# Transformer encoder layer and causal decoder with cross-attention and relative biases

A Trainium2 kernel in Tile, and a series of changes to it. Each change is traced through the code, then its result is given.

The kernel runs three blocks one after another: an encoder over 77 context rows, causal self-attention over 2048 decoder rows for each of two batches, and cross-attention with a feed-forward layer. TensorE does the matmuls and transposes into PSUM, VectorE and ScalarE evacuate them and compute biases, maxima and exponentials, GpSimd computes the inverse standard deviations and adds bias rows to the residuals, and the sync queue issues the loads and stores. The decoder works in steps of 512 rows; self-attention runs `values` one head pair behind `scores`, and `finish` one 128-row tile behind. Results of the self-attention block pass through the DRAM tiles `y1` to the last block. Every on-chip tile belongs to a pool tag with a fixed number of slots, and the generated waits on those tiles order the engines.

## The inputs

The reference program's inputs, by name, type and shape:

~~~text
x: float32 [2, 2048, 512]
ctx_1024: float32 [2, 77, 512]
L0_xattn_enc_in_w: float32 [1536, 512]
L0_xattn_enc_in_b: float32 [1536]
L0_xattn_enc_out_w: float32 [512, 512]
L0_xattn_enc_out_b: float32 [512]
L0_xattn_enc_ff1_w: float32 [2048, 512]
L0_xattn_enc_ff1_b: float32 [2048]
L0_xattn_enc_ff2_w: float32 [512, 2048]
L0_xattn_enc_ff2_b: float32 [512]
L0_xattn_enc_n1_s: float32 [512]
L0_xattn_enc_n1_b: float32 [512]
L0_xattn_enc_n2_s: float32 [512]
L0_xattn_enc_n2_b: float32 [512]
L0_xattn_enc_rel: float32 [256, 16]
L0_xattn_dec_sa_in_w: float32 [1536, 512]
L0_xattn_dec_sa_in_b: float32 [1536]
L0_xattn_dec_sa_out_w: float32 [512, 512]
L0_xattn_dec_sa_out_b: float32 [512]
L0_xattn_dec_ca_in_w: float32 [1536, 512]
L0_xattn_dec_ca_in_b: float32 [1536]
L0_xattn_dec_ca_out_w: float32 [512, 512]
L0_xattn_dec_ca_out_b: float32 [512]
L0_xattn_dec_ff1_w: float32 [2048, 512]
L0_xattn_dec_ff1_b: float32 [2048]
L0_xattn_dec_ff2_w: float32 [512, 2048]
L0_xattn_dec_ff2_b: float32 [512]
L0_xattn_dec_n1_s: float32 [512]
L0_xattn_dec_n1_b: float32 [512]
L0_xattn_dec_n2_s: float32 [512]
L0_xattn_dec_n2_b: float32 [512]
L0_xattn_dec_n3_s: float32 [512]
L0_xattn_dec_n3_b: float32 [512]
L0_xattn_dec_rel_self: float32 [256, 16]
L0_xattn_dec_rel_cross: float32 [256, 16]
~~~

## The kernel

This version passes the check below.

~~~python
import math
from contextlib import ExitStack
import concourse.bass as bass
import concourse.tile as tile
from concourse import mybir
from concourse.bass import ts
from concourse.masks import make_identity
from concourse._compat import with_exitstack
F32 = mybir.dt.float32
AF = mybir.ActivationFunctionType
ALU = mybir.AluOpType
AX = mybir.AxisListType
PSUM = bass.MemoryType.PSUM
DRAM = bass.MemoryType.DRAM
P = 128
B, T, S, D = 2, 2048, 77, 512
H, HD, DFF = 16, 32, 2048
NC = D // P
NF = DFF // P
HC = P // HD
MB = 512
NMB = T // MB
TB = MB // P
EPS = 1e-6
SCALE = 1.0 / math.sqrt(HD)
NEG = -1e30
LOWEST = -3.0e38
GH = 2
_VECS = [
    ("enc_n1_s", D), ("enc_n1_b", D), ("enc_n2_s", D), ("enc_n2_b", D),
    ("dec_n1_s", D), ("dec_n1_b", D), ("dec_n2_s", D), ("dec_n2_b", D),
    ("dec_n3_s", D), ("dec_n3_b", D),
    ("enc_in_b", 3 * D), ("dec_sa_in_b", 3 * D), ("dec_ca_in_b", 3 * D),
    ("enc_ff1_b", DFF), ("dec_ff1_b", DFF),
]
_COL, NVEC = {}, 0
for _n, _w in _VECS:
    _COL[_n] = NVEC
    NVEC += _w // P
_ROWS = ["enc_bv", "enc_out_b", "enc_ff2_b", "sa_bv", "dec_sa_out_b", "ca_bv", "dec_ca_out_b", "dec_ff2_b"]
LT = 384
RB = 32
NREL = 2 * P - 1
@with_exitstack
def tile_encoder_decoder(ctx: ExitStack, tc: tile.TileContext, ins, out):
    nc = tc.nc
    x, src = ins["x"], ins["ctx_1024"]
    out_rows = out.rearrange("b (m t p) d -> b m p t d", p=P, t=TB)
    x_rows = x.rearrange("b (m t p) d -> b m p t d", p=P, t=TB)
    def wchunk(name, c0, n=D):
        return ins[name][:, c0 : c0 + n].rearrange("(c p) o -> p c o", p=P)
    const = ctx.enter_context(tc.tile_pool(name="const", bufs=1))
    dram = ctx.enter_context(tc.tile_pool(name="dram", bufs=1, space=DRAM))
    ident = const.tile([P, P], F32, name="ident")
    make_identity(nc, ident)
    mhalf = const.tile([P, TB], F32, name="mhalf")
    nc.gpsimd.memset(mhalf, -0.5)
    vecs = const.tile([P, NVEC], F32, name="vecs")
    nc.sync.dma_start(vecs, ins["vecs"])
    ckT = const.tile([P, NC, B * S], F32, name="ckT")
    cv = const.tile([S, B, D], F32, name="cv")
    def vec(name, i):
        c = _COL[name] + i
        return vecs[:, c : c + 1]
    def bcast_row(pool, name):
        t = pool.tile([P, D], F32, name=f"row_{name}", tag=f"row_{name}")
        i = _ROWS.index(name)
        nc.sync.dma_start(t, ins["rows"][i : i + 1, :].to_broadcast([P, D]))
        return t
    tz = []
    with tc.tile_pool(name="rel", bufs=1) as rp:
        rel = rp.tile([H, 3, NREL], F32, name="rel")
        nc.sync.dma_start(rel, ins["rel"].rearrange("m h u -> h m u"))
        v = rp.tile([H, 3, LT], F32, name="v")
        nc.vector.memset(v, 0.0)
        for m in range(3):
            nc.vector.tensor_scalar(
                v[:, m, P : P + NREL], rel[:, m, :], rel[:, m, 0:1], None, ALU.subtract
            )
        nc.vector.memset(v[:, 1, 2 * P : LT], NEG)
        for m in range(3):
            z = dram.tile([H, RB + 1, LT], F32, name=f"tz{m}", tag=f"tz{m}")
            nc.sync.dma_start(z[:, :RB, :], v[:, m : m + 1, :].to_broadcast([H, RB, LT]))
            tz.append(z)
    def bias_tile(dst, m, nq, nk, off):
        flat = tz[m].rearrange("h b t -> h (b t)")
        for r0 in range(0, nq, RB):
            n = min(RB, nq - r0)
            o = off - r0
            skew = flat[:, o : o + RB * (LT - 1)].rearrange("h (b u) -> b h u", u=LT - 1)
            nc.sync.dma_start(dst[r0 : r0 + n], skew[:n, :, :nk])
    def layernorm(sb, sm, xs, npart):
        n = len(xs)
        st = sm.tile([P, TB, 6], F32, name="bnst", tag="bnst")
        mv = sm.tile([P, TB, 2], F32, name="bnmv", tag="bnmv")
        for i, xi in enumerate(xs):
            nc.vector.bn_stats(st[:npart, i, :], xi)
            nc.vector.bn_aggr(mv[:npart, i, :], st[:npart, i, :])
        ve = sm.tile([P, TB], F32, name="ve", tag="ve")
        nc.vector.tensor_scalar_add(ve[:npart, :n], mv[:npart, :n, 1], EPS)
        rs = sm.tile([P, TB], F32, name="rstd", tag="rstd")
        nc.gpsimd.tensor_tensor(rs[:npart, :n], ve[:npart, :n], mhalf[:npart, :n], ALU.pow)
        for i, xi in enumerate(xs):
            xn = sb.tile([P, D], F32, name="xn", tag="xn", bufs=2)[:npart]
            nc.vector.tensor_scalar(
                xn, xi, mv[:npart, i, 0:1], rs[:npart, i : i + 1], ALU.subtract, ALU.mult
            )
            yield i, xn
    def transposed(ps, tag, xn, npart, dst, scale=None, bias=None):
        pt = ps.tile([P, NC, P], F32, name="pt_" + tag, tag=tag)
        for c in range(NC):
            nc.tensor.transpose(pt[:, c, :npart], xn[:, ts(c, P)], ident[:npart, :npart])
        if scale is None:
            nc.vector.tensor_copy(dst, pt[:, :, :npart])
            return
        for c in range(NC):
            if c % 2:
                nc.scalar.activation(
                    dst[:, c, :], pt[:, c, :npart], AF.Identity, bias=vec(bias, c), scale=vec(scale, c)
                )
            else:
                nc.vector.tensor_scalar(
                    dst[:, c, :], pt[:, c, :npart], vec(scale, c), vec(bias, c), ALU.mult, ALU.add
                )
    def project(ps, tag, w, xT, n, done, nout=NC):
        for o in range(nout):
            mm = ps.tile([P, MB], F32, name="pr_" + tag, tag=tag)
            for c in range(NC):
                nc.tensor.matmul(
                    mm[:, :n], w[:, c, ts(o, P)], xT[:, c, :n], start=(c == 0), stop=(c == NC - 1)
                )
            done(o, mm[:, :n])
    def rows_of(ps, tag, xT, w, nrow, nch=NC):
        mm = ps.tile([P, D], F32, name="ro_" + tag, tag=tag)
        for c in range(nch):
            nc.tensor.matmul(mm[:nrow, :], xT[:, c, :], w[:, c, :], start=(c == 0), stop=(c == nch - 1))
        return mm[:nrow, :]
    def q_done(dst, name):
        def done(o, mm):
            nc.vector.tensor_scalar(dst[:, o, : mm.shape[1]], mm, vec(name, o), SCALE, ALU.add, ALU.mult)
        return done
    def k_done(dst, name):
        def done(o, mm):
            nc.scalar.activation(dst[:, o, : mm.shape[1]], mm, AF.Identity, bias=vec(name, NC + o))
        return done
    def relu_done(dst, name):
        def done(o, mm, f0=0):
            f = f0 + o
            d = dst[:, f, : mm.shape[1]]
            if f % 2:
                nc.scalar.activation(d, mm, AF.Relu, bias=vec(name, f))
            else:
                nc.vector.tensor_scalar(d, mm, vec(name, f), 0.0, ALU.add, ALU.max)
        return done
    def short_attention(sb, sm, ps, qT, kT, v, nq, bias, dst):
        sc = ps.tile([P, HC, 512], F32, name="sc", tag="sc", bufs=1)
        for g in range(NC):
            for r in range(HC):
                rows = slice(r * HD, (r + 1) * HD)
                nc.tensor.matmul(
                    sc[:nq, r, ts(g, S)], qT[rows, g, :], kT[rows, g, :], start=True, stop=True
                )
        s4 = sc[:nq, :, : NC * S].rearrange("p r (g k) -> p r g k", k=S)
        pr = sb.tile([P, HC, NC, S], F32, name="pr", tag="pr", bufs=2)
        prq = pr[:nq]
        if bias is not None:
            nc.vector.tensor_tensor(prq, s4, bias.rearrange("p (g r) k -> p r g k", r=HC), ALU.add)
            s4 = prq
        mx = sm.tile([P, HC, NC], F32, name="mx4", tag="mx4")
        nc.vector.tensor_reduce(mx[:nq], s4, AX.X, ALU.max)
        wide = [nq, HC, NC, S]
        nc.vector.tensor_tensor(prq, s4, mx[:nq, :, :, None].to_broadcast(wide), ALU.subtract)
        nc.scalar.activation(prq, prq, AF.Exp)
        su = sm.tile([P, HC, NC], F32, name="su4", tag="su4")
        nc.vector.tensor_reduce(su[:nq], prq, AX.X, ALU.add)
        ri = sm.tile([P, HC, NC], F32, name="ri4", tag="ri4")
        nc.vector.reciprocal(ri[:nq], su[:nq])
        nc.gpsimd.tensor_tensor(prq, prq, ri[:nq, :, :, None].to_broadcast(wide), ALU.mult)
        ot = ps.tile([P, NC, P], F32, name="ot", tag="ot", bufs=1)
        for g in range(NC):
            pt = ps.tile([S, HC, P], F32, name="pt", tag="pt", bufs=1)
            for r in range(HC):
                nc.tensor.transpose(pt[:, r, :nq], pr[:nq, r, g, :], ident[:nq, :nq])
            pts = sb.tile([S, HC, P], F32, name="pts", tag="pts", bufs=3)
            if g % 2:
                nc.vector.tensor_copy(pts[:, :, :nq], pt[:, :, :nq])
            else:
                nc.scalar.copy(pts[:, :, :nq], pt[:, :, :nq])
            for r in range(HC):
                h = g * HC + r
                nc.tensor.matmul(
                    ot[r * HD : (r + 1) * HD, g, :nq], v[:, ts(h, HD)], pts[:, r, :nq],
                    start=True, stop=True,
                )
        nc.scalar.copy(dst, ot[:, :, :nq])
    with tc.tile_pool(name="saw", bufs=1) as saw:
        w_sa = saw.tile([P, NC, 3 * D], F32, name="w_sa")
        w_sao = saw.tile([P, NC, D], F32, name="w_sao")
        with (
            tc.tile_pool(name="ew", bufs=6) as ew,
            tc.tile_pool(name="esb", bufs=1) as sb,
            tc.tile_pool(name="esm", bufs=2) as sm,
            tc.tile_pool(name="eps", bufs=2, space=PSUM) as ps,
        ):
            NS = B * S
            def weight(view):
                w = ew.tile([P, NC, D], F32, name="w", tag="w")
                nc.sync.dma_start(w, view)
                return w
            e = sb.tile([S, B, D], F32, name="e")
            nc.sync.dma_start(e, src.rearrange("b s d -> s b d"))
            wq = weight(wchunk("enc_in_wT", 0))
            wk = weight(wchunk("enc_in_wT", D))
            wv = weight(wchunk("enc_in_wT", 2 * D))
            bv = bcast_row(sb, "enc_bv")
            bo = bcast_row(sb, "enc_out_b")
            b2 = bcast_row(sb, "enc_ff2_b")
            cbv = bcast_row(sb, "ca_bv")
            eb = sb.tile([S, H, S], F32, name="eb")
            bias_tile(eb, 0, S, S, 255)
            def normed(n):
                nT = sb.tile([P, NC, NS], F32, name="nT", tag="nT", bufs=2)
                for b, xn in layernorm(sb, sm, [e[:, b, :] for b in range(B)], S):
                    transposed(ps, "mm", xn, S, nT[:, :, ts(b, S)], f"enc_{n}_s", f"enc_{n}_b")
                return nT
            def add_row(row):
                for b in range(B):
                    nc.gpsimd.tensor_tensor(e[:, b, :], e[:, b, :], row[:S], ALU.add)
            def add_back(b, mm):
                nc.vector.tensor_tensor(e[:, b, :], mm, e[:, b, :], ALU.add)
            nT = normed("n1")
            qT = sb.tile([P, NC, NS], F32, name="qT")
            kT = sb.tile([P, NC, NS], F32, name="kT")
            project(ps, "mm", wq, nT, NS, q_done(qT, "enc_in_b"))
            project(ps, "mm", wk, nT, NS, k_done(kT, "enc_in_b"))
            vv = sb.tile([S, B, D], F32, name="vv")
            for b in range(B):
                mm = rows_of(ps, "mm", nT[:, :, ts(b, S)], wv, S)
                nc.vector.tensor_tensor(vv[:, b, :], mm, bv[:S], ALU.add)
            wo = weight(wchunk("enc_out_wT", 0))
            w1 = [weight(wchunk("enc_ff1_wT", i * D)) for i in range(DFF // D)]
            add_row(bo)
            oT = sb.tile([P, NC, NS], F32, name="oT")
            for b in range(B):
                short_attention(
                    sb, sm, ps, qT[:, :, ts(b, S)], kT[:, :, ts(b, S)], vv[:, b, :], S, eb, oT[:, :, ts(b, S)]
                )
                add_back(b, rows_of(ps, "mm", oT[:, :, ts(b, S)], wo, S))
            nT = normed("n2")
            add_row(b2)
            hT = sb.tile([P, NF, NS], F32, name="hT")
            done = relu_done(hT, "enc_ff1_b")
            for i, w in enumerate(w1):
                project(ps, "mm", w, nT, NS, lambda o, mm, i=i: done(o, mm, i * NC))
            w2 = [
                weight(ins["enc_ff2_wT"][i * D : (i + 1) * D, :].rearrange("(c p) o -> p c o", p=P))
                for i in range(DFF // D)
            ]
            mms = [ps.tile([P, D], F32, name=f"ff2_{b}", tag="mm") for b in range(B)]
            for i, w in enumerate(w2):
                for b in range(B):
                    for c in range(NC):
                        nc.tensor.matmul(
                            mms[b][:S, :], hT[:, i * NC + c, ts(b, S)], w[:, c, :],
                            start=(i == 0 and c == 0), stop=(i == len(w2) - 1 and c == NC - 1),
                        )
            for b in range(B):
                add_back(b, mms[b][:S, :])
            wk = weight(wchunk("dec_ca_in_wT", D))
            wv = weight(wchunk("dec_ca_in_wT", 2 * D))
            nc.sync.dma_start(w_sa, wchunk("dec_sa_in_wT", 0, 3 * D))
            nc.sync.dma_start(w_sao, wchunk("dec_sa_out_wT", 0))
            mT = sb.tile([P, NC, NS], F32, name="mT")
            for b in range(B):
                transposed(ps, "mm", e[:, b, :], S, mT[:, :, ts(b, S)])
            project(ps, "mm", wk, mT, NS, k_done(ckT, "dec_ca_in_b"))
            for b in range(B):
                mm = rows_of(ps, "mm", mT[:, :, ts(b, S)], wv, S)
                nc.vector.tensor_tensor(cv[:, b, :], mm, cbv[:S], ALU.add)
        y1 = [
            [dram.tile([P, TB, D], F32, name=f"y1_{b}_{m}", tag=f"y1_{b}_{m}") for m in range(NMB)]
            for b in range(B)
        ]
        with (
            tc.tile_pool(name="ac", bufs=1) as ac,
            tc.tile_pool(name="asb", bufs=1) as sb,
            tc.tile_pool(name="asm", bufs=2) as sm,
            tc.tile_pool(name="aps", bufs=4, space=PSUM) as ps,
        ):
            bias = ac.tile([P, H, 2 * P], F32, name="bias")
            bias_tile(bias, 1, P, 2 * P, 127)
            bv = bcast_row(ac, "sa_bv")
            bo = bcast_row(ac, "dec_sa_out_b")
            heads = ac.tile([H, NC, P], F32, name="heads")
            nc.gpsimd.memset(heads, 1.0)
            flat = heads.rearrange("h g c -> h (g c)")
            nc.gpsimd.affine_select(
                out=flat, in_=flat, compare_op=ALU.is_ge, fill=0.0, base=0,
                pattern=[[1, D]], channel_multiplier=-HD,
            )
            nc.gpsimd.affine_select(
                out=flat, in_=flat, compare_op=ALU.is_ge, fill=0.0, base=HD - 1,
                pattern=[[-1, D]], channel_multiplier=HD,
            )
            kT = ac.tile([P, NC, T], F32, name="kT")
            vv = ac.tile([P, T // P, D], F32, name="vv")
            def new_x(b, m):
                xts = [sb.tile([P, D], F32, name="xt", tag="xt", bufs=6) for _ in range(TB)]
                for t, xt in enumerate(xts):
                    nc.sync.dma_start(xt, x_rows[b, m, :, t, :])
                return xts
            def qkv(m, xts):
                nT = sb.tile([P, NC, MB], F32, name="nT", tag="nT")
                for t, xn in layernorm(sb, sm, xts, P):
                    transposed(ps, "s", xn, P, nT[:, :, ts(t, P)], "dec_n1_s", "dec_n1_b")
                    nc.gpsimd.tensor_tensor(xts[t], xts[t], bo, ALU.add)
                qT = sb.tile([P, NC, MB], F32, name="qT", tag="qT")
                project(ps, "s", w_sa[:, :, 0:D], nT, MB, q_done(qT, "dec_sa_in_b"))
                project(ps, "s", w_sa[:, :, D : 2 * D], nT, MB, k_done(kT[:, :, ts(m, MB)], "dec_sa_in_b"))
                for t in range(TB):
                    mm = rows_of(ps, "s", nT[:, :, ts(t, P)], w_sa[:, :, 2 * D : 3 * D], P)
                    nc.vector.tensor_tensor(vv[:, m * TB + t, :], mm, bv, ALU.add)
                return qT
            def scores(qT, i, h0, sums):
                qc = ts(i % TB, P)
                near = max(0, i - 1) * P
                width = (i + 1) * P
                pieces = [(near, width - near)] + [(k, min(512, near - k)) for k in range(0, near, 512)]
                prs = [sb.tile([P, T], F32, name="p", tag="p", bufs=5) for _ in range(GH)]
                mx = sm.tile([P, GH, 8], F32, name="mx", tag="mx")
                for n, (k0, kn) in enumerate(pieces):
                    for j in range(GH):
                        h = h0 + j
                        rows = slice((h % HC) * HD, (h % HC + 1) * HD)
                        s = ps.tile([P, 512], F32, name="s", tag="s")
                        nc.tensor.matmul(
                            s[:, :kn], qT[rows, h // HC, qc], kT[rows, h // HC, k0 : k0 + kn],
                            start=True, stop=True,
                        )
                        top = mx[:, j, n : n + 1]
                        if n == 0:
                            nc.vector.tensor_tensor_reduce(
                                prs[j][:, k0 : k0 + kn], s[:, :kn], bias[:, h, 2 * P - kn : 2 * P],
                                1.0, LOWEST, ALU.add, ALU.max, accum_out=top,
                            )
                        else:
                            nc.vector.tensor_scalar(
                                prs[j][:, k0 : k0 + kn], s[:, :kn], 1.0, None, ALU.mult, ALU.max,
                                accum_out=top,
                            )
                nm = sm.tile([P, GH], F32, name="nm", tag="nm")
                nc.vector.tensor_reduce(nm, mx[:, :, : len(pieces)], AX.X, ALU.max, negate=True)
                for j in range(GH):
                    nc.scalar.activation(
                        prs[j][:, :width], prs[j][:, :width], AF.Exp, bias=nm[:, j : j + 1],
                        accum_out=sums[:, h0 + j : h0 + j + 1],
                    )
                return prs
            evacuated = [0]
            def values(prs, i, h0, ot):
                nb = i + 1
                for k0 in range(0, nb, 2):
                    kb = min(2, nb - k0)
                    pt = ps.tile([P, 2, GH, P], F32, name="pt", tag="pt", bufs=2)
                    for k in range(kb):
                        for j in range(GH):
                            nc.tensor.transpose(pt[:, k, j, :], prs[j][:, ts(k0 + k, P)], ident)
                    pts = sb.tile([P, 2, GH, P], F32, name="pts", tag="pts", bufs=3)
                    if evacuated[0] % 2:
                        nc.vector.tensor_copy(pts[:, :kb], pt[:, :kb])
                    else:
                        nc.scalar.copy(pts[:, :kb], pt[:, :kb])
                    evacuated[0] += 1
                    for k in range(kb):
                        for j in range(GH):
                            h = h0 + j
                            r = h % HC
                            nc.tensor.matmul(
                                ot[r * HD : (r + 1) * HD, h // HC, :],
                                vv[:, k0 + k, ts(h, HD)], pts[:, k, j, :],
                                start=(k0 + k == 0), stop=(k0 + k == nb - 1),
                            )
            def finish(b, i, xt, ot, sums):
                ri = sm.tile([P, H], F32, name="ri", tag="ri")
                nc.vector.reciprocal(ri, sums)
                rt = ps.tile([P, 512], F32, name="rt", tag="s")
                nc.tensor.matmul(rt[:H, :P], ri, ident, start=True, stop=True)
                riT = sm.tile([H, P], F32, name="riT", tag="riT")
                nc.vector.tensor_copy(riT, rt[:H, :P])
                rb = ps.tile([P, NC, P], F32, name="rb", tag="s")
                for g in range(NC):
                    nc.tensor.matmul(rb[:, g, :], heads[:, g, :], riT, start=True, stop=True)
                oT = sb.tile([P, NC, P], F32, name="oT", tag="oT")
                nc.scalar.copy(oT, rb)
                nc.vector.tensor_tensor(oT, ot, oT, ALU.mult)
                mm = rows_of(ps, "s", oT, w_sao, P)
                t = i % TB
                nc.vector.tensor_tensor(xt, mm, xt, ALU.add)
                nc.sync.dma_start(y1[b][i // TB][:, t, :], xt)
            steps = [(b, m) for b in range(B) for m in range(NMB)]
            xts = new_x(*steps[0])
            last = None
            ended = None
            for n, (b, m) in enumerate(steps):
                cur = xts
                qT = qkv(m, cur)
                if n + 1 < len(steps):
                    xts = new_x(*steps[n + 1])
                for t in range(TB):
                    i = m * TB + t
                    sums = sm.tile([P, H], F32, name="sums", tag="sums")
                    ot = ps.tile([P, NC, P], F32, name="ot", tag="ot", bufs=2)
                    for h0 in range(0, H, GH):
                        prs = scores(qT, i, h0, sums)
                        if last is not None:
                            values(*last)
                        last = (prs, i, h0, ot)
                        if ended is not None and h0 == GH:
                            finish(*ended)
                            ended = None
                    ended = (b, i, cur[t], ot, sums)
                if m == NMB - 1:
                    values(*last)
                    finish(*ended)
                    last = ended = None
    with (
        tc.tile_pool(name="bw", bufs=1) as bw,
        tc.tile_pool(name="bsb", bufs=1) as sb,
        tc.tile_pool(name="bsm", bufs=3) as sm,
        tc.tile_pool(name="bps", bufs=2, space=PSUM) as ps,
    ):
        w_q = bw.tile([P, NC, D], F32, name="w_q")
        w_o = bw.tile([P, NC, D], F32, name="w_o")
        w_1 = bw.tile([P, NC, DFF], F32, name="w_1")
        w_2 = bw.tile([P, NF, D], F32, name="w_2")
        nc.sync.dma_start(w_q, wchunk("dec_ca_in_wT", 0))
        cb = [bw.tile([P, H, S], F32, name=f"cb{i}") for i in range(2)]
        for i in range(2):
            bias_tile(cb[i], 2, P, S, 255 - P * i)
        bo = bcast_row(bw, "dec_ca_out_b")
        b2 = bcast_row(bw, "dec_ff2_b")
        def new_y(b, m):
            ys = [sb.tile([P, D], F32, name="y", tag="y", bufs=10) for _ in range(TB)]
            for t, y in enumerate(ys):
                nc.sync.dma_start(y, y1[b][m][:, t, :])
            return ys
        def normed(ys, n, row):
            nT = sb.tile([P, NC, MB], F32, name="nT", tag="nT", bufs=2)
            for t, xn in layernorm(sb, sm, ys, P):
                transposed(ps, "mm", xn, P, nT[:, :, ts(t, P)], f"dec_{n}_s", f"dec_{n}_b")
                nc.gpsimd.tensor_tensor(ys[t], ys[t], row, ALU.add)
            return nT
        def cross(b, m, ys):
            nT = normed(ys, "n2", bo)
            qT = sb.tile([P, NC, MB], F32, name="qT", tag="qT")
            project(ps, "mm", w_q, nT, MB, q_done(qT, "dec_ca_in_b"))
            oT = sb.tile([P, NC, MB], F32, name="oT", tag="oT")
            for t in range(TB):
                i = m * TB + t
                short_attention(
                    sb, sm, ps, qT[:, :, ts(t, P)], ckT[:, :, ts(b, S)], cv[:, b, :], P,
                    cb[i] if i < 2 else None, oT[:, :, ts(t, P)],
                )
                mm = rows_of(ps, "mm", oT[:, :, ts(t, P)], w_o, P)
                nc.vector.tensor_tensor(ys[t], mm, ys[t], ALU.add)
        def feed_forward(b, m, ys):
            nT = normed(ys, "n3", b2)
            hT = sb.tile([P, NF, MB], F32, name="hT", tag="hT")
            project(ps, "mm", w_1, nT, MB, relu_done(hT, "dec_ff1_b"), nout=NF)
            for t in range(TB):
                mm = rows_of(ps, "mm", hT[:, :, ts(t, P)], w_2, P, nch=NF)
                nc.vector.tensor_tensor(ys[t], mm, ys[t], ALU.add)
                nc.sync.dma_start(out_rows[b, m, :, t, :], ys[t])
        steps = [(b, m) for b in range(B) for m in range(NMB)]
        ys = new_y(*steps[0])
        nc.sync.dma_start(w_o, wchunk("dec_ca_out_wT", 0))
        nc.sync.dma_start(w_1, wchunk("dec_ff1_wT", 0, DFF))
        nc.sync.dma_start(w_2, ins["dec_ff2_wT"].rearrange("(c p) o -> p c o", p=P))
        cross(*steps[0], ys)
        for n, (b, m) in enumerate(steps):
            cur = ys
            if n + 1 < len(steps):
                ys = new_y(*steps[n + 1])
                cross(*steps[n + 1], ys)
            feed_forward(b, m, cur)
def _laid_out(inputs):
    import numpy as np
    g = {k.removeprefix("L0_xattn_"): np.asarray(v) for k, v in inputs.items()}
    arrays = {"x": g["x"], "ctx_1024": g["ctx_1024"]}
    for n in ("enc_in_w", "enc_out_w", "enc_ff1_w", "enc_ff2_w", "dec_sa_in_w", "dec_sa_out_w",
              "dec_ca_in_w", "dec_ca_out_w", "dec_ff1_w", "dec_ff2_w"):
        arrays[n + "T"] = g[n].T
    arrays["vecs"] = np.concatenate([g[n].reshape(-1, P).T for n, _ in _VECS], axis=1)
    values = {"enc_bv": g["enc_in_b"][2 * D :], "sa_bv": g["dec_sa_in_b"][2 * D :], "ca_bv": g["dec_ca_in_b"][2 * D :]}
    arrays["rows"] = np.stack([values[n] if n in values else g[n] for n in _ROWS])
    arrays["rel"] = np.stack(
        [np.concatenate([g[n][P - 1 : 0 : -1], g[n][P:]]).T for n in ("enc_rel", "dec_rel_self", "dec_rel_cross")]
    )
    return {n: np.ascontiguousarray(a) for n, a in arrays.items()}
def kernel(**inputs):
    import concourse.bacc as _bacc
    from concourse.bass_utils import run_bass_kernel_spmd as _run
    nc = _bacc.Bacc("TRN2", target_bir_lowering=False, num_devices=1)
    arrays, ins = {}, {}
    for name, a in _laid_out(inputs).items():
        arrays[f"in_{name}_dram"] = a
        ins[name] = nc.dram_tensor(
            f"in_{name}_dram", a.shape, mybir.dt.from_np(a.dtype), kind="ExternalInput"
        ).ap()
    out = nc.dram_tensor("out_0_dram", (B, T, D), F32, kind="ExternalOutput").ap()
    with tile.TileContext(nc) as tc:
        tile_encoder_decoder(tc, ins, out)
    r = _run(nc, [arrays], core_ids=[0])
    return r.results[0]["out_0_dram"]
~~~

## The check

Each version is built for the chip and then run in the instruction-level simulator with its race detector on. The run must end, and the outputs must be finite and agree with the reference within bounds. A version can fail by a data race (a PSUM bank conflict among them), a semaphore race, a deadlock, NaN or inf, wrong values, a read of memory that it has not written, or a refusal by the build. The simulator fills memory that was never written with NaN and refuses most reads of bytes that still belong to an earlier tile. Tile gives a tile its slot at its first write; tiles of one tag take their slots in the order in which the code first writes them, while other ready work may be reordered; a deadlock over slots is found when the kernel is built.

## Change 1, to the kernel above

~~~diff
--- before.py
+++ after.py
@@ -33,10 +33,10 @@
     ("enc_in_b", 3 * D), ("dec_sa_in_b", 3 * D), ("dec_ca_in_b", 3 * D),
     ("enc_ff1_b", DFF), ("dec_ff1_b", DFF),
 ]
-_COL, NVEC = {}, 0
+_COL = {}
 for _n, _w in _VECS:
-    _COL[_n] = NVEC
-    NVEC += _w // P
+    _COL[_n] = sum(w // P for w in (dict(_VECS[: [x for x, _ in _VECS].index(_n)])).values())
+NVEC = sum(w // P for _, w in _VECS)
 _ROWS = ["enc_bv", "enc_out_b", "enc_ff2_b", "sa_bv", "dec_sa_out_b", "ca_bv", "dec_ca_out_b", "dec_ff2_b"]
 LT = 384
 RB = 32
@@ -89,7 +89,7 @@
             o = off - r0
             skew = flat[:, o : o + RB * (LT - 1)].rearrange("h (b u) -> b h u", u=LT - 1)
             nc.sync.dma_start(dst[r0 : r0 + n], skew[:n, :, :nk])
-    def layernorm(sb, sm, xs, npart):
+    def layernorm(sm, xs, npart, dsts):
         n = len(xs)
         st = sm.tile([P, TB, 6], F32, name="bnst", tag="bnst")
         mv = sm.tile([P, TB, 2], F32, name="bnmv", tag="bnmv")
@@ -101,7 +101,7 @@
         rs = sm.tile([P, TB], F32, name="rstd", tag="rstd")
         nc.gpsimd.tensor_tensor(rs[:npart, :n], ve[:npart, :n], mhalf[:npart, :n], ALU.pow)
         for i, xi in enumerate(xs):
-            xn = sb.tile([P, D], F32, name="xn", tag="xn", bufs=2)[:npart]
+            xn = dsts(i)
             nc.vector.tensor_scalar(
                 xn, xi, mv[:npart, i, 0:1], rs[:npart, i : i + 1], ALU.subtract, ALU.mult
             )
@@ -218,9 +218,11 @@
             cbv = bcast_row(sb, "ca_bv")
             eb = sb.tile([S, H, S], F32, name="eb")
             bias_tile(eb, 0, S, S, 255)
+            def new_xn(i):
+                return sb.tile([S, D], F32, name="xn", tag="xn", bufs=2)
             def normed(n):
                 nT = sb.tile([P, NC, NS], F32, name="nT", tag="nT", bufs=2)
-                for b, xn in layernorm(sb, sm, [e[:, b, :] for b in range(B)], S):
+                for b, xn in layernorm(sm, [e[:, b, :] for b in range(B)], S, new_xn):
                     transposed(ps, "mm", xn, S, nT[:, :, ts(b, S)], f"enc_{n}_s", f"enc_{n}_b")
                 return nT
             def add_row(row):
@@ -311,7 +313,8 @@
                 return xts
             def qkv(m, xts):
                 nT = sb.tile([P, NC, MB], F32, name="nT", tag="nT")
-                for t, xn in layernorm(sb, sm, xts, P):
+                new = lambda i: sb.tile([P, D], F32, name="xn", tag="xn", bufs=2)
+                for t, xn in layernorm(sm, xts, P, new):
                     transposed(ps, "s", xn, P, nT[:, :, ts(t, P)], "dec_n1_s", "dec_n1_b")
                     nc.gpsimd.tensor_tensor(xts[t], xts[t], bo, ALU.add)
                 qT = sb.tile([P, NC, MB], F32, name="qT", tag="qT")
@@ -440,18 +443,18 @@
         bo = bcast_row(bw, "dec_ca_out_b")
         b2 = bcast_row(bw, "dec_ff2_b")
         def new_y(b, m):
-            ys = [sb.tile([P, D], F32, name="y", tag="y", bufs=10) for _ in range(TB)]
-            for t, y in enumerate(ys):
-                nc.sync.dma_start(y, y1[b][m][:, t, :])
-            return ys
-        def normed(ys, n, row):
+            y = sb.tile([P, TB, D], F32, name="y", tag="y", bufs=3)
+            nc.sync.dma_start(y, y1[b][m])
+            return y
+        def normed(y, n, row):
             nT = sb.tile([P, NC, MB], F32, name="nT", tag="nT", bufs=2)
-            for t, xn in layernorm(sb, sm, ys, P):
+            new = lambda i: sb.tile([P, D], F32, name="xn", tag="xn", bufs=2)
+            for t, xn in layernorm(sm, [y[:, t, :] for t in range(TB)], P, new):
                 transposed(ps, "mm", xn, P, nT[:, :, ts(t, P)], f"dec_{n}_s", f"dec_{n}_b")
-                nc.gpsimd.tensor_tensor(ys[t], ys[t], row, ALU.add)
+                nc.gpsimd.tensor_tensor(y[:, t, :], y[:, t, :], row, ALU.add)
             return nT
-        def cross(b, m, ys):
-            nT = normed(ys, "n2", bo)
+        def cross(b, m, y):
+            nT = normed(y, "n2", bo)
             qT = sb.tile([P, NC, MB], F32, name="qT", tag="qT")
             project(ps, "mm", w_q, nT, MB, q_done(qT, "dec_ca_in_b"))
             oT = sb.tile([P, NC, MB], F32, name="oT", tag="oT")
@@ -462,26 +465,26 @@
                     cb[i] if i < 2 else None, oT[:, :, ts(t, P)],
                 )
                 mm = rows_of(ps, "mm", oT[:, :, ts(t, P)], w_o, P)
-                nc.vector.tensor_tensor(ys[t], mm, ys[t], ALU.add)
-        def feed_forward(b, m, ys):
-            nT = normed(ys, "n3", b2)
+                nc.vector.tensor_tensor(y[:, t, :], mm, y[:, t, :], ALU.add)
+        def feed_forward(b, m, y):
+            nT = normed(y, "n3", b2)
             hT = sb.tile([P, NF, MB], F32, name="hT", tag="hT")
             project(ps, "mm", w_1, nT, MB, relu_done(hT, "dec_ff1_b"), nout=NF)
             for t in range(TB):
                 mm = rows_of(ps, "mm", hT[:, :, ts(t, P)], w_2, P, nch=NF)
-                nc.vector.tensor_tensor(ys[t], mm, ys[t], ALU.add)
-                nc.sync.dma_start(out_rows[b, m, :, t, :], ys[t])
+                nc.vector.tensor_tensor(y[:, t, :], mm, y[:, t, :], ALU.add)
+                nc.sync.dma_start(out_rows[b, m, :, t, :], y[:, t, :])
         steps = [(b, m) for b in range(B) for m in range(NMB)]
-        ys = new_y(*steps[0])
+        y = new_y(*steps[0])
         nc.sync.dma_start(w_o, wchunk("dec_ca_out_wT", 0))
         nc.sync.dma_start(w_1, wchunk("dec_ff1_wT", 0, DFF))
         nc.sync.dma_start(w_2, ins["dec_ff2_wT"].rearrange("(c p) o -> p c o", p=P))
-        cross(*steps[0], ys)
+        cross(*steps[0], y)
         for n, (b, m) in enumerate(steps):
-            cur = ys
+            cur = y
             if n + 1 < len(steps):
-                ys = new_y(*steps[n + 1])
-                cross(*steps[n + 1], ys)
+                y = new_y(*steps[n + 1])
+                cross(*steps[n + 1], y)
             feed_forward(b, m, cur)
 def _laid_out(inputs):
     import numpy as np
~~~

This change computes `_COL` and `NVEC` as sums, gives `layernorm` a `dsts` callback for `xn`, and makes `y` one `[P, TB, D]` tile with three slots. Two things are to be checked: whether every `y` slot is free of its earlier step's accesses before `new_y` reloads it, and whether the pools of the last block fit in SBUF together with `const`.

`new_y` takes one `y` tile of a three-slot tag and fills it with a single load of `y1[b][m]`. In trip `n` the load for step `n + 1` takes the slot of step `n - 2`, whose last access, `nc.sync.dma_start(out_rows[b, m, :, t, :], y[:, t, :])` with `t` = 3, stands in `feed_forward` two trips earlier. Steps `n` and `n - 1` hold the other two slots, so each reload waits only for accesses that the code has already issued. The slots turn without overlap.

`const` holds 512 + 32 + 448 + 2464 + 4096 = 7552 bytes per partition, and `bw` holds 2 × 8192 + 2 × 32768 + 2 × 4928 + 2 × 2048 = 95872. The Trainium skill, page "SBUF — State Buffer", puts the usable space at about 208 KiB, or 212992 bytes, which leaves at most 109568. `bsb` asks for `y` 3 × 8192, `nT` 2 × 8192, `xn` 2 × 2048, `qT` and `oT` 8192 each, `pr` 2 × 4928, `pts` 3 × 2048 and `hT` 32768. The sum is 110208 bytes, at least 640 more than remain, so `bsb` cannot be placed.

Verdict: the build refuses it.

Result: the version was refused by the build.

~~~text
ValueError: Not enough space for pool "bsb" with 107.625 kb per partition, max_allocated=0 in MemoryType.SB. There was 106.84375 kb per partition left
  Pool allocated at kernel.py:431
  line 515, in kernel: tile_encoder_decoder(tc, ins, out)
~~~

## Change 2, to the kernel above

~~~diff
--- before.py
+++ after.py
@@ -33,10 +33,10 @@
     ("enc_in_b", 3 * D), ("dec_sa_in_b", 3 * D), ("dec_ca_in_b", 3 * D),
     ("enc_ff1_b", DFF), ("dec_ff1_b", DFF),
 ]
-_COL, NVEC = {}, 0
+_COL = {}
 for _n, _w in _VECS:
-    _COL[_n] = NVEC
-    NVEC += _w // P
+    _COL[_n] = sum(w // P for w in (dict(_VECS[: [x for x, _ in _VECS].index(_n)])).values())
+NVEC = sum(w // P for _, w in _VECS)
 _ROWS = ["enc_bv", "enc_out_b", "enc_ff2_b", "sa_bv", "dec_sa_out_b", "ca_bv", "dec_ca_out_b", "dec_ff2_b"]
 LT = 384
 RB = 32
@@ -89,7 +89,7 @@
             o = off - r0
             skew = flat[:, o : o + RB * (LT - 1)].rearrange("h (b u) -> b h u", u=LT - 1)
             nc.sync.dma_start(dst[r0 : r0 + n], skew[:n, :, :nk])
-    def layernorm(sb, sm, xs, npart):
+    def layernorm(sm, xs, npart, dsts):
         n = len(xs)
         st = sm.tile([P, TB, 6], F32, name="bnst", tag="bnst")
         mv = sm.tile([P, TB, 2], F32, name="bnmv", tag="bnmv")
@@ -101,7 +101,7 @@
         rs = sm.tile([P, TB], F32, name="rstd", tag="rstd")
         nc.gpsimd.tensor_tensor(rs[:npart, :n], ve[:npart, :n], mhalf[:npart, :n], ALU.pow)
         for i, xi in enumerate(xs):
-            xn = sb.tile([P, D], F32, name="xn", tag="xn", bufs=2)[:npart]
+            xn = dsts(i)
             nc.vector.tensor_scalar(
                 xn, xi, mv[:npart, i, 0:1], rs[:npart, i : i + 1], ALU.subtract, ALU.mult
             )
@@ -218,9 +218,11 @@
             cbv = bcast_row(sb, "ca_bv")
             eb = sb.tile([S, H, S], F32, name="eb")
             bias_tile(eb, 0, S, S, 255)
+            def new_xn(i):
+                return sb.tile([S, D], F32, name="xn", tag="xn", bufs=2)
             def normed(n):
                 nT = sb.tile([P, NC, NS], F32, name="nT", tag="nT", bufs=2)
-                for b, xn in layernorm(sb, sm, [e[:, b, :] for b in range(B)], S):
+                for b, xn in layernorm(sm, [e[:, b, :] for b in range(B)], S, new_xn):
                     transposed(ps, "mm", xn, S, nT[:, :, ts(b, S)], f"enc_{n}_s", f"enc_{n}_b")
                 return nT
             def add_row(row):
@@ -311,7 +313,8 @@
                 return xts
             def qkv(m, xts):
                 nT = sb.tile([P, NC, MB], F32, name="nT", tag="nT")
-                for t, xn in layernorm(sb, sm, xts, P):
+                new = lambda i: sb.tile([P, D], F32, name="xn", tag="xn", bufs=2)
+                for t, xn in layernorm(sm, xts, P, new):
                     transposed(ps, "s", xn, P, nT[:, :, ts(t, P)], "dec_n1_s", "dec_n1_b")
                     nc.gpsimd.tensor_tensor(xts[t], xts[t], bo, ALU.add)
                 qT = sb.tile([P, NC, MB], F32, name="qT", tag="qT")
@@ -446,7 +449,8 @@
             return ys
         def normed(ys, n, row):
             nT = sb.tile([P, NC, MB], F32, name="nT", tag="nT", bufs=2)
-            for t, xn in layernorm(sb, sm, ys, P):
+            new = lambda i: sb.tile([P, D], F32, name="xn", tag="xn", bufs=2)
+            for t, xn in layernorm(sm, ys, P, new):
                 transposed(ps, "mm", xn, P, nT[:, :, ts(t, P)], f"dec_{n}_s", f"dec_{n}_b")
                 nc.gpsimd.tensor_tensor(ys[t], ys[t], row, ALU.add)
             return nT
~~~

This change computes `_COL` and `NVEC` as sums over `_VECS` and has `layernorm` take its `xn` tile from a `dsts` callback supplied by each caller. Two things are to be checked: whether each `_COL` entry is the column at which its vector starts in `vecs`, and whether each callback returns an `xn` tile of `npart` partitions from a pool open at the call.

The loop sets `_COL[_n]` from `dict(_VECS[: [x for x, _ in _VECS].index(_n)])`. The 15 names differ, so `index` finds the vector's own position and the dict keeps every entry before it. The sums run 0, 4, 8 up to 36 for the ten norm vectors, then 40, 52, 64, 76 and 92, and `NVEC` is 40 + 36 + 32 = 108. `_laid_out` concatenates `g[n].reshape(-1, P).T` in the same order, so each entry is its vector's first column.

`layernorm` writes `xn = dsts(i)` from `xi` and `mv[:npart, i, 0:1]`. The encoder passes `S` = 77 and `new_xn`, which makes `[S, D]`; `qkv` and the last block's `normed` pass `P` and a lambda that makes `[P, D]`. Each callback looks up `sb` when it is called, and the generator advances inside its own block's loop, where `sb` is `esb`, `asb` or `bsb`. `transposed` reads each `xn` before the next is made, and the tag keeps `bufs=2` of 2048 bytes, so both places hold.

Verdict: it passes the check.

Result: the version passed the check.

## Change 3, on top of change 2

~~~diff
--- before.py
+++ after.py
@@ -286,8 +286,8 @@
         with (
             tc.tile_pool(name="ac", bufs=1) as ac,
             tc.tile_pool(name="asb", bufs=1) as sb,
-            tc.tile_pool(name="asm", bufs=2) as sm,
-            tc.tile_pool(name="aps", bufs=4, space=PSUM) as ps,
+            tc.tile_pool(name="asm", bufs=3) as sm,
+            tc.tile_pool(name="aps", bufs=2, space=PSUM) as ps,
         ):
             bias = ac.tile([P, H, 2 * P], F32, name="bias")
             bias_tile(bias, 1, P, 2 * P, 127)
~~~

This change raises the default slot count of the `asm` pool to three and lowers that of the PSUM pool `aps` to two. Two things are to be checked: whether two slots of tag `s` serve `qkv`, `scores` and `finish` without a circular wait, and whether `asm` with three slots per tag fits in SBUF beside `const`, `saw`, `ac` and `asb`.

Every tile of tag `s` takes one slot and is evacuated by an instruction that needs no later tile of the tag. In `qkv`, `pt` and each `mm` are read straight into `nT`, `qT`, `kT` or `vv`. In `scores` each `s` is read into `prs[j]`. In `finish`, `rt` is copied to `riT` before `rb` is filled, and `rb` is copied to `oT` before `rows_of` fills `mm`. The next tile takes a free slot of the tag, and the readers of the tiles before it stand earlier in the code, so no circle forms.

`asm` takes its count from the pool: `bnst` 96 bytes, `bnmv`, `ve`, `rstd` and `nm` 32 each, `sums`, `mx` and `ri` 64 each and `riT` 512, which is 928 per slot and 2784 for three. Beside it stand `const` with 7552, `saw` with 32768, `ac` with 88064 and `asb` with 81920 bytes, together 210304. Of the usable space of about 208 KiB, at most 2688 bytes are left. `asm` needs at least 96 bytes more than that, so the pool finds no room and the build stops.

Verdict: the build refuses it.

Result: the version was refused by the build.

~~~text
ValueError: Not enough space for pool "asm" with 2.71875 kb per partition, max_allocated=0 in MemoryType.SB. There was 2.46875 kb per partition left
  Pool allocated at kernel.py:289
  line 516, in kernel: tile_encoder_decoder(tc, ins, out)
~~~

## Change 4, on top of change 2

~~~diff
--- before.py
+++ after.py
@@ -286,7 +286,7 @@
         with (
             tc.tile_pool(name="ac", bufs=1) as ac,
             tc.tile_pool(name="asb", bufs=1) as sb,
-            tc.tile_pool(name="asm", bufs=2) as sm,
+            tc.tile_pool(name="asm", bufs=3) as sm,
             tc.tile_pool(name="aps", bufs=4, space=PSUM) as ps,
         ):
             bias = ac.tile([P, H, 2 * P], F32, name="bias")
@@ -307,16 +307,15 @@
             kT = ac.tile([P, NC, T], F32, name="kT")
             vv = ac.tile([P, T // P, D], F32, name="vv")
             def new_x(b, m):
-                xts = [sb.tile([P, D], F32, name="xt", tag="xt", bufs=6) for _ in range(TB)]
-                for t, xt in enumerate(xts):
-                    nc.sync.dma_start(xt, x_rows[b, m, :, t, :])
-                return xts
-            def qkv(m, xts):
+                xt = sb.tile([P, TB, D], F32, name="xt", tag="xt", bufs=2)
+                nc.sync.dma_start(xt, x_rows[b, m])
+                return xt
+            def qkv(b, m, xt):
                 nT = sb.tile([P, NC, MB], F32, name="nT", tag="nT")
                 new = lambda i: sb.tile([P, D], F32, name="xn", tag="xn", bufs=2)
-                for t, xn in layernorm(sm, xts, P, new):
+                for t, xn in layernorm(sm, [xt[:, t, :] for t in range(TB)], P, new):
                     transposed(ps, "s", xn, P, nT[:, :, ts(t, P)], "dec_n1_s", "dec_n1_b")
-                    nc.gpsimd.tensor_tensor(xts[t], xts[t], bo, ALU.add)
+                    nc.gpsimd.tensor_tensor(xt[:, t, :], xt[:, t, :], bo, ALU.add)
                 qT = sb.tile([P, NC, MB], F32, name="qT", tag="qT")
                 project(ps, "s", w_sa[:, :, 0:D], nT, MB, q_done(qT, "dec_sa_in_b"))
                 project(ps, "s", w_sa[:, :, D : 2 * D], nT, MB, k_done(kT[:, :, ts(m, MB)], "dec_sa_in_b"))
@@ -393,22 +392,23 @@
                 rb = ps.tile([P, NC, P], F32, name="rb", tag="s")
                 for g in range(NC):
                     nc.tensor.matmul(rb[:, g, :], heads[:, g, :], riT, start=True, stop=True)
+                rbs = sb.tile([P, NC, P], F32, name="rbs", tag="rbs")
+                nc.scalar.copy(rbs, rb)
                 oT = sb.tile([P, NC, P], F32, name="oT", tag="oT")
-                nc.scalar.copy(oT, rb)
-                nc.vector.tensor_tensor(oT, ot, oT, ALU.mult)
+                nc.vector.tensor_tensor(oT, ot, rbs, ALU.mult)
                 mm = rows_of(ps, "s", oT, w_sao, P)
                 t = i % TB
-                nc.vector.tensor_tensor(xt, mm, xt, ALU.add)
-                nc.sync.dma_start(y1[b][i // TB][:, t, :], xt)
+                nc.vector.tensor_tensor(xt[:, t, :], mm, xt[:, t, :], ALU.add)
+                nc.sync.dma_start(y1[b][i // TB][:, t, :], xt[:, t, :])
             steps = [(b, m) for b in range(B) for m in range(NMB)]
-            xts = new_x(*steps[0])
+            xt = new_x(*steps[0])
             last = None
             ended = None
             for n, (b, m) in enumerate(steps):
-                cur = xts
-                qT = qkv(m, cur)
+                cur = xt
+                qT = qkv(b, m, cur)
                 if n + 1 < len(steps):
-                    xts = new_x(*steps[n + 1])
+                    xt = new_x(*steps[n + 1])
                 for t in range(TB):
                     i = m * TB + t
                     sums = sm.tile([P, H], F32, name="sums", tag="sums")
@@ -421,7 +421,7 @@
                         if ended is not None and h0 == GH:
                             finish(*ended)
                             ended = None
-                    ended = (b, i, cur[t], ot, sums)
+                    ended = (b, i, cur, ot, sums)
                 if m == NMB - 1:
                     values(*last)
                     finish(*ended)
@@ -443,19 +443,18 @@
         bo = bcast_row(bw, "dec_ca_out_b")
         b2 = bcast_row(bw, "dec_ff2_b")
         def new_y(b, m):
-            ys = [sb.tile([P, D], F32, name="y", tag="y", bufs=10) for _ in range(TB)]
-            for t, y in enumerate(ys):
-                nc.sync.dma_start(y, y1[b][m][:, t, :])
-            return ys
-        def normed(ys, n, row):
+            y = sb.tile([P, TB, D], F32, name="y", tag="y", bufs=3)
+            nc.sync.dma_start(y, y1[b][m])
+            return y
+        def normed(y, n, row):
             nT = sb.tile([P, NC, MB], F32, name="nT", tag="nT", bufs=2)
             new = lambda i: sb.tile([P, D], F32, name="xn", tag="xn", bufs=2)
-            for t, xn in layernorm(sm, ys, P, new):
+            for t, xn in layernorm(sm, [y[:, t, :] for t in range(TB)], P, new):
                 transposed(ps, "mm", xn, P, nT[:, :, ts(t, P)], f"dec_{n}_s", f"dec_{n}_b")
-                nc.gpsimd.tensor_tensor(ys[t], ys[t], row, ALU.add)
+                nc.gpsimd.tensor_tensor(y[:, t, :], y[:, t, :], row, ALU.add)
             return nT
-        def cross(b, m, ys):
-            nT = normed(ys, "n2", bo)
+        def cross(b, m, y):
+            nT = normed(y, "n2", bo)
             qT = sb.tile([P, NC, MB], F32, name="qT", tag="qT")
             project(ps, "mm", w_q, nT, MB, q_done(qT, "dec_ca_in_b"))
             oT = sb.tile([P, NC, MB], F32, name="oT", tag="oT")
@@ -466,26 +465,26 @@
                     cb[i] if i < 2 else None, oT[:, :, ts(t, P)],
                 )
                 mm = rows_of(ps, "mm", oT[:, :, ts(t, P)], w_o, P)
-                nc.vector.tensor_tensor(ys[t], mm, ys[t], ALU.add)
-        def feed_forward(b, m, ys):
-            nT = normed(ys, "n3", b2)
+                nc.vector.tensor_tensor(y[:, t, :], mm, y[:, t, :], ALU.add)
+        def feed_forward(b, m, y):
+            nT = normed(y, "n3", b2)
             hT = sb.tile([P, NF, MB], F32, name="hT", tag="hT")
             project(ps, "mm", w_1, nT, MB, relu_done(hT, "dec_ff1_b"), nout=NF)
             for t in range(TB):
                 mm = rows_of(ps, "mm", hT[:, :, ts(t, P)], w_2, P, nch=NF)
-                nc.vector.tensor_tensor(ys[t], mm, ys[t], ALU.add)
-                nc.sync.dma_start(out_rows[b, m, :, t, :], ys[t])
+                nc.vector.tensor_tensor(y[:, t, :], mm, y[:, t, :], ALU.add)
+                nc.sync.dma_start(out_rows[b, m, :, t, :], y[:, t, :])
         steps = [(b, m) for b in range(B) for m in range(NMB)]
-        ys = new_y(*steps[0])
+        y = new_y(*steps[0])
         nc.sync.dma_start(w_o, wchunk("dec_ca_out_wT", 0))
         nc.sync.dma_start(w_1, wchunk("dec_ff1_wT", 0, DFF))
         nc.sync.dma_start(w_2, ins["dec_ff2_wT"].rearrange("(c p) o -> p c o", p=P))
-        cross(*steps[0], ys)
+        cross(*steps[0], y)
         for n, (b, m) in enumerate(steps):
-            cur = ys
+            cur = y
             if n + 1 < len(steps):
-                ys = new_y(*steps[n + 1])
-                cross(*steps[n + 1], ys)
+                y = new_y(*steps[n + 1])
+                cross(*steps[n + 1], y)
             feed_forward(b, m, cur)
 def _laid_out(inputs):
     import numpy as np
~~~

This change makes `xt` and `y` whole `[P, TB, D]` tiles with two and three slots, adds an `rbs` tile in `finish`, and gives `asm` three slots. Two things are to be checked: whether the pools open in each decoder block fit in SBUF together, and whether `new_x` can reuse an `xt` slot that `ended` still holds without a race or deadlock.

`const` holds 7552 bytes per partition, `saw` 32768 for `w_sa` and `w_sao`, and `ac` 16384 + 3 × 2048 + 2 × 32768 = 88064. Of the usable space of about 208 KiB, at most 84608 bytes remain for `asb`. That pool now asks for `xt` 2 × 8192, `nT` 8192, `xn` 2 × 2048, `qT` 8192, `p` 5 × 8192, `pts` 3 × 2048, `rbs` 2048 and `oT` 2048, which is 88064. It is at least 3456 bytes too large. Two more pools also exceed the space: `asm` at three slots follows `asb`, and `bsb` with `y` at 3 × 8192 belongs to a later block, so `asb` is met first.

`new_x` for step `n + 1` takes the slot of step `n - 1`, whose row tile 3 is, within a batch, still in `ended`. The load must wait for that `finish`, which reads `ot`, `sums` and the old `xt`, and comes after scores built from step `n` in the other slot. None of these needs the new load, so no circle closes there; the block fails on space, because `asb` cannot be placed.

Verdict: the build refuses it.

Result: the version was refused by the build.

~~~text
ValueError: Not enough space for pool "asb" with 86 kb per partition, max_allocated=0 in MemoryType.SB. There was 82.46875 kb per partition left
  Pool allocated at kernel.py:288
  line 515, in kernel: tile_encoder_decoder(tc, ins, out)
~~~

## Change 5, on top of change 2

~~~diff
--- before.py
+++ after.py
@@ -101,7 +101,7 @@
         rs = sm.tile([P, TB], F32, name="rstd", tag="rstd")
         nc.gpsimd.tensor_tensor(rs[:npart, :n], ve[:npart, :n], mhalf[:npart, :n], ALU.pow)
         for i, xi in enumerate(xs):
-            xn = dsts(i)
+            xn = sb.tile([P, D], F32, name="xn", tag="xn", bufs=2)[:npart]
             nc.vector.tensor_scalar(
                 xn, xi, mv[:npart, i, 0:1], rs[:npart, i : i + 1], ALU.subtract, ALU.mult
             )
~~~

This change makes `layernorm` allocate `xn` from `sb` again and slice it to `npart`, while its signature keeps `dsts` and has no `sb` parameter. Two things are to be checked: whether the name `sb` inside `layernorm` resolves to the pool open at each call, and whether the sliced `xn` has the shape that `transposed` needs in all three blocks.

`layernorm` is defined inside `tile_encoder_decoder` and assigns no `sb`, so the name refers to the variable of the enclosing function. That variable is bound by `as sb` in three `with` statements, to `esb`, `asb` and `bsb` in turn. `layernorm` is a generator, and its body runs only as the `for` loops in the two `normed` functions and in `qkv` advance. Each loop runs inside its own block, so `sb` is the open pool of that block at every call. The argument `dsts` is accepted and not called, so `layernorm` alone allocates tag `xn`, always with `bufs=2`.

The tile is `[P, D]`, sliced by `[:npart]`. In the encoder `npart` is `S` = 77, so `xn` is 77 by 512 and matches `e[:, b, :]`, `mv[:npart, i, 0:1]` and `ident[:npart, :npart]` in `transposed`. In the other two blocks `npart` is 128 and the slice is the whole tile. A slot is 2048 bytes per partition with `[S, D]` or `[P, D]`, so no pool grows and all three callers get the shape they need.

Verdict: it passes the check.

Result: the version passed the check.
